# A change to a kernel

A Trainium2 kernel in raw Bass. Each change is traced through the code before it is run; then its result is given, and at the end why.

## The inputs

From the reference program:

~~~python
kernel_name = 'mk_hybrid_d1_jaxref_r8_fc5d6f'
~~~

The reference program's inputs, by name, type and shape:

~~~text
L0_attn_a_x: float32 [1, 2048, 128]
L0_attn_a_adaptive_scale: float32 [16]
L0_attn_a_Wq: float32 [1024, 128]
L0_attn_a_bq: float32 [1024]
L0_attn_a_Wk: float32 [1024, 128]
L0_attn_a_bk: float32 [1024]
L0_attn_a_Wv: float32 [1024, 128]
L0_attn_a_bv: float32 [1024]
L0_attn_a_Wo: float32 [128, 1024]
L0_attn_a_bo: float32 [128]
L0_attn_a_gamma: float32 [128]
L0_attn_a_beta: float32 [128]
L0_attn_b_w_aq: float32 [128, 8, 128]
L0_attn_b_w_ak: float32 [128, 8, 128]
L0_attn_b_w_av: float32 [128, 8, 128]
L0_attn_b_w_ao: float32 [8, 128, 128]
L0_ffn_W1: float32 [128, 512]
L0_ffn_b1: float32 [512]
L0_ffn_W2: float32 [512, 128]
L0_ffn_b2: float32 [128]
~~~

## The kernel

This version passes the check below. Parts that the changes do not touch are left out, as marked.

~~~python
from contextlib import ExitStack
import numpy as np
import concourse.bass as bass
from concourse import mybir
F32 = mybir.dt.float32
F32R = mybir.dt.float32r
F16 = mybir.dt.float16
I32 = mybir.dt.int32
ALU = mybir.AluOpType
ACT = mybir.ActivationFunctionType
X_AXIS = mybir.AxisListType.X
P = 128
T = 2048
D = 128
TILES = T // P
BLK = 512
BLOCKS = T // BLK
BT = BLK // P
EPS = 1e-5
HA, DA = 16, 64
SCALE_A = DA ** -0.5
ITER_A = HA // 2
UNITS_A = 2 * BLOCKS
STEPS_A = TILES // 2
G_A = UNITS_A * STEPS_A
SLOTS_A = 4
LAG_A = 3
PR_SLOTS = 3
HEAD_STEPS = (0, 4)
# ... lines 30 to 36 left out
HB, DB = 8, 128
# ... lines 38 to 45 left out
SLOTS_B = 4
PR_SLOTS_B = 3
INTER = 512
CH = INTER // P
SETTLE = [("y", 0), ("y", 1), ("y", 2), ("x", 0), ("x", 1), ("y", 3), ("x", 2), ("x", 3)]
SLOTS_LN = 8
LIFT = float(np.log(2.0 ** 8))
ROW_UNIT = 2.0 ** 15
# ... lines 54 to 56 left out
G_B = 2 * sum(steps_b(q) for q in range(BLOCKS))
def ring_items_a(ul, step, first, last):
    hs, qb = divmod(ul, BLOCKS)
# ... lines 60 to 69 left out
    if not (last and hs == 1) and qb < 3 and step in HEAD_STEPS:
        part = HEAD_STEPS.index(step)
# ... lines 72 to 103 left out
def ring_items_b(ul, step, first, last):
    hs, qb = divmod(ul, BLOCKS)
    items = []
    for item in ITEMS_OF_PLAN_B[qb, step]:
# ... lines 108 to 110 left out
        if item[0] in ("turned", "output") and first and ul == 0:
            continue
        items.append(item)
    if last and ul == UNITS_B - 1 and step in SETTLED_STEPS:
        items.append(("settled", SETTLED_STEPS.index(step)))
    return items
def target_unit(ul, target):
    hs, qb = divmod(ul, BLOCKS)
    return (hs + (target < qb)) * BLOCKS + target
def count_items(items_of, units, steps_of, last=False):
    return sum(len(items_of(ul, s, False, last)) for ul in range(units) for s in range(steps_of(ul)))
RING_A = count_items(ring_items_a, UNITS_A, lambda ul: STEPS_A)
# ... lines 123 to 129 stand in the diff
def number_items_a():
    table, n = {}, LEAD_A
    for it in range(ITER_A):
        for ul in range(UNITS_A):
            for step in range(STEPS_A):
                items = ring_items_a(ul, step, it == 0, it == ITER_A - 1)
                table[(it * UNITS_A + ul) * STEPS_A + step] = [(n + i, item) for i, item in enumerate(items)]
                n += len(items)
    assert n == END_A - 2
    return table
ITEMS_A = number_items_a()
def last_values_item(head):
    if head == 0:
        return BLOCKS + 1
    return max(n for g in range((head - 1) * BLOCKS * STEPS_A, head * BLOCKS * STEPS_A)
# ... lines 145 to 151 stand in the diff
            items_at[g].append((n, item))
            if item[0] == "rows":
                rows_of[it * UNITS_B + target_unit(ul, item[1])] = n
            elif item[0] == "values":
                values_of[it * 2 + ul // BLOCKS + 1] = n
            n += 1
    return items_at, rows_of, values_of, n
# ... lines 159 to 170 left out
def build(nc, x, adaptive_scale, Wq, bq, Wk, bk, Wv, bv, Wo, bo, gamma, beta,
          w_aq, w_ak, w_av, w_ao, W1, b1, W2, b2, rope_cos, rope_sin, out):
    ctx = ExitStack()
    with ctx:
        def sb(name, shape, dt=F32):
            return ctx.enter_context(nc.sbuf_tensor(name, shape, dt))
        def pb(name, shape):
            return ctx.enter_context(nc.psum_tensor(name, shape, F32))
        def sem(name):
            return ctx.enter_context(nc.semaphore(name))
        X = sb("X", [P, TILES, D])
        XN = sb("XN", [P, TILES, D])
        XNT = sb("XNT", [P, T])
        VP = sb("VP", [P, 2, TILES, VCOL], F16)
        PAB = sb("PAB", [P, TILES * VB])
        PBUF = sb("PBUF", [P, 3 * 2 * BLK])
# ... lines 187 to 192 stand in the diff
        b_up = sb("b_up", [P, 3 * HB])
        b_down = sb("b_down", [P, 3 * HB])
        exp_scale_b = sb("exp_scale_b", [P, HB])
        lifts_b = sb("lifts_b", [P, HB])
        RAW = sb("RAW", [P, 4 * HA * DA])
        PR = sb("PR", [P, 2, 2 * BLK])
        VF = sb("VF", [P, 2, BLK])
        F = sb("F", [P, 2, BLK])
        HS = sb("HS", [P, BLOCKS, BLK], F16)
        LS = sb("LS", [P, BLOCKS, BLK], F16)
# ... lines 203 to 214 left out
        AT = sb("AT", [P, BLK])
        AB = sb("AB", [P, BT, DB])
        SHARED = sb("SHARED", [P, max(HA * WCOL + HA + 8 * D + T, 2 * T + HB * D)])
# ... lines 218 to 221 left out
        bo_b = sb("bo_b", [P, D])
        gamma_b = sb("gamma_b", [P, D])
        beta_b = sb("beta_b", [P, D])
        b2_b = sb("b2_b", [P, D])
        b1c = sb("b1c", [P, CH])
        eps = sb("eps", [P, 1])
        stats = sb("stats", [P, BT, 6])
# ... lines 229 to 234 stand in the diff
        rden = sb("rden", [P, BT])
        ones_f = sb("ones_f", [P, P])
        bv_col = sb("bv_col", [P, HA // 2])
        vsum = sb("vsum", [P, 1])
# ... lines 239 to 242 left out
        KH16, KL16, QH16, QL16 = ([sb(f"{name}16_{i}", [P, T], F16) for i in range(2)]
# ... lines 244 to 256 left out
        QKB = SHARED[:, HA * WCOL:HA * WCOL + HA]
# ... lines 258 to 260 left out
        XH, XL = XNT[:, 0:T // 2].bitcast(F16), XNT[:, T // 2:T].bitcast(F16)
        COS = SHARED[:, 0:T]
        SIN = SHARED[:, T:2 * T]
        WAO = SHARED[:, 2 * T:2 * T + HB * D].rearrange("p (h c) -> p h c", c=D)
        WQKB = RAW[:, 0:HB * 2 * DB].rearrange("p (h a c) -> p h a c", a=2, c=DB)
        WVB = RAW[:, HB * 2 * DB:HB * 3 * DB].rearrange("p (h c) -> p h c", c=DB)
        half_ab = SLOTS_A * BLK
        PA = PAB[:, 0:half_ab].bitcast(F16).rearrange("p (s q) -> p s q", s=SLOTS_A)
        PB = PAB[:, half_ab:2 * half_ab].bitcast(F16).rearrange("p (s q) -> p s q", s=SLOTS_A)
        VBS = PAB[:, :].bitcast(F16).rearrange("p (a t c) -> p a t c", a=2, c=VB)
        w_scaled = PAB[:, half_ab:2 * half_ab].rearrange("p (h c) -> p h c", c=P)
        bv_wide = PAB[:, 0:8 * P].rearrange("p (j c) -> p j c", c=P)
        PRA = [PR[:, 0, :], PR[:, 1, :], VF[:, :, :].rearrange("p a q -> p (a q)")]
        PRB = [PR[:, 0, 0:BLK], PR[:, 0, BLK:2 * BLK], PBUF[:, 4 * BLK:5 * BLK]]
# ... lines 275 to 280 stand in the diff
        mask_raw = F[:, 0, 0:2 * P].rearrange("p (a c) -> p a c", a=2)
        ST = [pb(f"ST{i}", [P, 2 * BLK]) for i in range(2)]
        RING = [pb(f"RING{i}", [P, BLK]) for i in range(2)]
        OO = pb("OO", [P, 2 * BLK])
        O = [OO[:, 0:BLK], OO[:, BLK:2 * BLK]]
        RING3 = [RING[0], RING[1], O[1]]
        QUARTER = [ST[i // 2][:, (i % 2) * BLK:(i % 2 + 1) * BLK] for i in range(4)]
        SB = [QUARTER[0], QUARTER[1]]
        OB = [(O[0], QUARTER[2]), (O[1], QUARTER[2])]
        TURN_B = [O[0], QUARTER[0], QUARTER[1], O[0]]
        RING3B = [RING[0], RING[1], QUARTER[3]]
# ... lines 292 to 301 left out
        wb_high = sem("wb_high")
        wb_low = sem("wb_low")
        p_low_ready_b = sem("p_low_ready_b")
        vb_high = sem("vb_high")
        const_r = sem("const_r")
        chain = sem("chain")
        pchain = sem("pchain")
# ... lines 309 to 314 stand in the diff
        xnt_put = sem("xnt_put")
        xnt_ready = sem("xnt_ready")
        wt_put = sem("wt_put")
# ... lines 318 to 339 left out
        bweights = sem("bweights")
        hid_put = sem("hid_put")
        hid_ready = sem("hid_ready")
        ffn_put = sem("ffn_put")
# ... lines 344 to 347 left out
        def phase(n):
            s = Phase()
            s.ring_put = sem(f"ring_put_{n}")
            s.ring_taken = sem(f"ring_taken_{n}")
            s.rope_summed = sem(f"rope_summed_{n}")
            s.high_ready = sem(f"high_ready_{n}")
            s.operands_ready = sem(f"operands_ready_{n}")
# ... lines 355 to 361 left out
        sa, sbb = phase("a"), phase("b")
        def wait(eng, s, value):
            if not isinstance(value, int) or value > 0:
                eng.wait_ge(s, value)
        def move_queries(eng, hs, blk):
            q = slice(blk * BLK, (blk + 1) * BLK)
            high, low = HS[:, blk, :], LS[:, blk, :]
            for dst, src in ((QL16[hs][0:DA, q], high[0:DA, :]), (QL16[hs][DA:P, q], low[0:DA, :]),
                             (QH16[hs][DA:P, q], high[0:DA, :])):
                eng.dma_start(dst, src).then_inc(parts_moved[blk], 16)
        def move_keys(eng, hs, blk):
            q = slice(blk * BLK, (blk + 1) * BLK)
            high, low = HS[:, blk, :], LS[:, blk, :]
# ... lines 375 to 423 left out
        def _(pool):
            tick = [0]
            def link(ins):
                tick[0] += 1
                ins.then_inc(pchain, 1)
                pool.wait_ge(pchain, tick[0])
# ... lines 430 to 443 left out
            for i in range(2):
                pool.memset(QH16[i][0:DA, :], 0.0)
                link(pool.memset(KL16[i][0:DA, :], 0.0))
                ins = pool.memset(KL16[i][0:BT, :], ROW_UNIT)
            ins.then_inc(consts, 1)
            pool.memset(VP[:, :, :, 0:V1_AT], 1.0).then_inc(ones_set, 1)
            for i in range(4):
                pool.wait_ge(wh_ready, i + 1)
                pool.tensor_tensor(WL[:, i * 4:i * 4 + 4, 0:P], w_scaled[:, i * 4:i * 4 + 4, :],
                                   WH[:, i * 4:i * 4 + 4, 0:P], ALU.subtract).then_inc(wl_ready, 1)
# ... lines 454 to 456 left out
            pool.tensor_tensor(bv_wide, bv_col[:, :].unsqueeze(2).broadcast_to((P, 8, P)),
                               vup[:, 0:1].unsqueeze(2).broadcast_to((P, 8, P)), ALU.mult).then_inc(bv_ready, 1)
            def p_low(step, g):
                pool.wait_ge(sa.exps, g + 1)
                wait(pool, sa.pv, g - SLOTS_A + 1)
# ... lines 462 to 466 left out
            pool.tensor_tensor(XN[:, :, :], XN[:, :, :], bo_b[:, :].unsqueeze(1).broadcast_to((P, TILES, D)),
                               ALU.add).then_inc(xbo, 1)
            pool.tensor_tensor(X[:, :, :], X[:, :, :], beta_b[:, :].unsqueeze(1).broadcast_to((P, TILES, D)),
                               ALU.add).then_inc(xbo, 1)
# ... lines 471 to 473 left out
            def scale_weights_b(head):
# ... lines 475 to 479 left out
                pool.tensor_tensor(wb_tmp[:, head % 2, 2 * DB:3 * DB], WVB[:, head, :],
                                   b_up[:, at:at + 1].broadcast_to((P, DB)), ALU.mult).then_inc(wb_put, 1)
            def low_weights_b(head):
                pool.wait_ge(wb_high, head + 1)
                pool.tensor_tensor(WLB[:, head, :], wb_tmp[:, head % 2, :], WHB[:, head, :], ALU.subtract
                                   ).then_inc(wb_low, 1)
            for head in range(2):
                scale_weights_b(head)
            for b in range(BLOCKS):
                if b == 3:
                    for head in range(2):
                        low_weights_b(head)
                pool.wait_ge(y_applied, b + 1)
# ... lines 493 to 513 stand in the diff
                c0 = max(0, step - BT * (ul % BLOCKS)) * P
                pool.wait_ge(sbb.exps, g + 1)
                wait(pool, sbb.pv, g - SLOTS_B + 1)
                pool.tensor_tensor(PAL[:, g % SLOTS_B, c0:BLK], PRB[g % PR_SLOTS_B][:, c0:BLK],
                                   PAH[:, g % SLOTS_B, c0:BLK], ALU.subtract).then_inc(p_low_ready_b, 1)
                prepared = it * 2 + ul // BLOCKS + 2
                if prepared < HB and (ul % BLOCKS, step) == (2, 7):
                    scale_weights_b(prepared)
# ... lines 522 to 530 stand in the diff
                act.wait_ge(var_ready, n + 1)
                slot = n % SLOTS_LN
                act.activation(std[:, slot, :], meanvar[:, slot, :, 1], ACT.Sqrt, bias=eps[:, :]
                               ).then_inc(std_ready, 1)
            def transposed_block(n, bank):
                act.wait_ge(xnt_put, n + 1)
                b = n % BLOCKS
                act.activation(XNT[:, b * BLK:(b + 1) * BLK], bank, ACT.Copy).then_inc(xnt_ready, 1)
# ... lines 539 to 542 left out
            for half in range(2):
                act.activation(PAB[:, half * 8 * P:(half + 1) * 8 * P].rearrange("p (h c) -> p h c", c=P),
                               wqk_raw[:, half * 8:half * 8 + 8, :], ACT.Square, scale=16.0).then_inc(squared, 1)
# ... lines 546 to 548 left out
            def high_block(n, bank):
                act.wait_ge(xnt_put, n + 1)
                q = slice(n % BLOCKS * BLK, (n % BLOCKS + 1) * BLK)
                act.activation(XH[:, q], bank[:, :], ACT.Copy).then_inc(xh_ready, 1)
# ... lines 553 to 558 left out
            for b in range(2):
                high_block(2 + b, O[b])
                act.wait_ge(sa.ring_taken, b + 1)
                move_keys(act, 0, b)
            act.wait_ge(vscale_ready, 2)
            for i in range(2):
                act.wait_ge(wt_put, 4 + i + 1)
                act.activation(WH[:, i * 8:(i + 1) * 8, WV_AT:WCOL], QUARTER[i].rearrange("p (a c) -> p a c", c=DA),
                               ACT.Copy, scale=vup[:, 0:1]).then_inc(wv_high, 1)
            for b in range(2, BLOCKS):
                act.wait_ge(sa.ring_taken, b + 1)
                move_keys(act, 0, b)
            for i in range(2):
                act.wait_ge(wt_put, 6 + i + 1)
                act.activation(WoT[:, i * 4:i * 4 + 4, :], QUARTER[2 + i].rearrange("p (a c) -> p a c", c=P),
                               ACT.Copy, scale=vdown[:, 0:1]).then_inc(wt_act, 1)
            for g in range(ITER_A * G_A):
                u, step = divmod(g, STEPS_A)
                wait(act, p_low_ready, g - PR_SLOTS + 1)
                act.wait_ge(sa.scores, g + 1)
                head = u // BLOCKS
                scale = exp_scale[:, head:head + 1]
                act.activation(PRA[g % PR_SLOTS], ST[step % 2][:, :], ACT.Exp, scale=scale)
                wait(act, sa.pv, g - SLOTS_A + 1)
                act.activation(PA[:, step % SLOTS_A, :], ST[step % 2][:, :], ACT.Exp, scale=scale
                               ).then_inc(sa.exps, 1)
                if u == 1 and step in (1, 3, 5):
                    act.wait_ge(bweights, 48)
# ... lines 587 to 645 stand in the diff
                c0 = max(0, step - BT * qb) * P
                scale = exp_scale_b[:, head:head + 1]
                wait(act, p_low_ready_b, g - PR_SLOTS_B + 1)
                act.wait_ge(sbb.scores, g + 1)
                act.activation(PRB[g % PR_SLOTS_B][:, c0:BLK], SB[g % 2][:, c0:BLK], ACT.Exp, scale=scale)
                wait(act, sbb.pv, g - SLOTS_B + 1)
                act.activation(PAH[:, g % SLOTS_B, c0:BLK], SB[g % 2][:, c0:BLK], ACT.Exp, scale=scale
                               ).then_inc(sbb.exps, 1)
                for n, item in ITEMS_B[g]:
                    if item[0] == "values":
                        values_high_b(1 - hs, item[1], RING3B[n % 3], n)
                if head + 2 < HB and (qb, step) == (2, 10):
                    high_weights_b(head + 2)
                if g == len(PLACES_B) - TILES + 3:
# ... lines 660 to 666 stand in the diff
            deviations(4 * BLOCKS + 2)
            relus(1, 0)
            deviations(4 * BLOCKS + 3)
            relus(1, 1)
            for b in range(2, BLOCKS):
                last_block(b)
                relus(1, b)
        @block.vector
        def _(dve):
            tick = [0]
            def link(ins):
                ins.then_inc(chain, 1)
                tick[0] += 1
                dve.wait_ge(chain, tick[0])
            def statistics(n, b, src):
                for i in range(BT):
                    ins = dve.bn_stats(stats[:, i, :], src[:, b * BT + i, :])
                link(ins)
                for i in range(BT):
                    ins = dve.bn_aggr(meanvar[:, n % SLOTS_LN, i, :], stats[:, i, :])
                ins.then_inc(var_ready, 1)
            def normalise(n, b, src=X, signal=xn_ready):
                slot = n % SLOTS_LN
                dve.wait_ge(std_ready, n + 1)
                dve.reciprocal(rstd[:, slot, :], std[:, slot, :]).then_inc(rstd_ready, 1)
                dve.wait_ge(rstd_ready, n + 1)
                for i in range(BT):
                    ins = dve.tensor_scalar(XN[:, b * BT + i, :], src[:, b * BT + i, :], meanvar[:, slot, i, 0:1],
                                            rstd[:, slot, i:i + 1], ALU.subtract, ALU.mult)
                ins.then_inc(signal, 1)
# ... lines 697 to 752 left out
            def low_block(count, b, bank):
                dve.wait_ge(xh_ready, count)
                q = slice(b * BLK, (b + 1) * BLK)
                dve.tensor_tensor(XL[:, q], bank[:, :], XH[:, q], ALU.subtract).then_inc(xnt_ready, 1)
# ... lines 757 to 764 left out
            def take_projected_a(head, blk, bank, item):
                dve.wait_ge(sa.ring_put, item + 1)
                wait(dve, parts_moved[blk], head * MOVES * 16)
                bias = QKB[:, head:head + 1]
# ... lines 769 to 800 left out
            def take_turned(s, bank, item):
                dve.wait_ge(s.ring_put, item + 1)
                dve.tensor_copy(AT[:, :], bank[:, :]).then_inc(s.ring_taken, 1)
# ... lines 804 to 808 left out
            def sum_squares_b(i):
                dve.wait_ge(b_squared, i + 1)
                src = PBUF[:, i * 8 * DB:(i + 1) * 8 * DB].rearrange("p (h c) -> p h c", c=DB)
# ... lines 812 to 840 left out
            def normalise_a(ul, units_done):
                hs, qb = divmod(ul, BLOCKS)
                dve.wait_ge(sa.pv, units_done * STEPS_A)
                o = O[0][:, 0:BT * V2_AT].rearrange("p (q c) -> p q c", c=V2_AT)
                link(dve.reciprocal(rden[:, :], o[:, :, 0]))
                dve.tensor_tensor(A2[:, qb * BT:(qb + 1) * BT, hs * DA:(hs + 1) * DA], o[:, :, V1_AT:V2_AT],
                                  rden[:, :].unsqueeze(2).broadcast_to((P, BT, DA)), ALU.mult
                                  ).then_inc(a2_ready, 1)
# ... lines 849 to 865 left out
            dve.tensor_tensor(bo_b[:, :], bo_b[:, :], QUARTER[2][:, 0:D], ALU.add).then_inc(bo_ready, 1)
# ... lines 867 to 875 left out
            for g in range(ITER_A * G_A):
# ... lines 877 to 882 left out
                for n, item in ITEMS_A[g]:
# ... lines 884 to 897 left out
                    else:
                        take_output(sa, bank, n, XN, (qb - 1) % BLOCKS)
            def settle(*places):
                for i in places:
                    what, b = SETTLE[i]
                    if what == "x":
                        a = X[:, b * BT:(b + 1) * BT, :]
                        dve.wait_ge(y_ready, b + 1)
                        link(dve.tensor_tensor(a, a, XN[:, b * BT:(b + 1) * BT, :], ALU.add))
                    else:
# ... lines 908 to 936 stand in the diff
                wait(dve, sbb.operands_ready, index - 1)
                s, r = j % 2, bank
                q = slice(j // 2 * BLK, (j // 2 + 1) * BLK)
                half = DB // 2
                dve.tensor_tensor(F[:, s, :], r[:, :], COS[:, q], ALU.mult)
                dve.tensor_tensor(SWAP[0:half, s, :], r[half:P, :], SIN[0:half, q], ALU.mult)
                dve.tensor_tensor(SWAP[half:P, s, :], r[0:half, :], SIN[half:P, q], ALU.mult
                                  ).then_inc(sbb.ring_taken, 1)
            def normalise_b(ul, steps_done):
# ... lines 946 to 949 left out
                link(dve.reciprocal(rden[:, 3:4], fourth[:, 0:1]))
                dve.tensor_scalar(AB[:, 3, :], fourth[:, V1B_AT:V2B_AT], rden[:, 3:4], None, ALU.mult
                                  ).then_inc(sbb.fourth_taken, 1)
                dve.tensor_tensor(AB[:, 0:3, :], o[:, :, V1B_AT:V2B_AT],
                                  rden[:, 0:3].unsqueeze(2).broadcast_to((P, 3, DB)), ALU.mult
                                  ).then_inc(sbb.o_taken, 1)
            def take_values_b(hs, part, bank, item, count):
                dve.wait_ge(vb_high, count)
# ... lines 958 to 986 stand in the diff
                n = ROWS_LEAD_B + 1 + i
                take_max(sbb, RING3B[n % 3], n, qt, c, BLK if c < 1 else (qt + 1) * P, 2, i == 2 * BT - 1, 0)
            take_rows(sbb, RING3B[(LEAD_B - 1) % 3], LEAD_B - 1, MROW[0:BT, 1, :])
            def last_ln(b):
                dve.wait_ge(var_ready, 4 * BLOCKS + b)
                statistics(4 * BLOCKS + b, b, X)
            def take_settled(b, bank, item):
                dve.wait_ge(sbb.ring_put, item + 1)
                dve.tensor_copy(XNT[:, b * BLK:(b + 1) * BLK], bank[:, :]).then_inc(sbb.ring_taken, 1)
            for g, (it, ul, step) in enumerate(PLACES_B):
# ... lines 997 to 999 left out
                if place == 1:
                    dve.wait_ge(sbb.ring_taken, output_of_last_head_b(1) + 1)
# ... lines 1002 to 1028 left out
            dve.wait_ge(sbb.ring_taken, n)
# ... lines 1030 to 1034 left out
            dve.wait_ge(sbb.ring_taken, n + 2)
# ... lines 1036 to 1040 left out
        def _(pe):
            def turn_block(n, b, bank):
                for i in range(BT):
                    ins = pe.transpose(bank[:, i * P:(i + 1) * P], XN[:, b * BT + i, :], ident[:, :])
# ... lines 1045 to 1048 left out
            for i in range(8):
# ... lines 1050 to 1065 left out
                src = (wqk_raw, wqk_raw, wqk_raw, wqk_raw, wv_raw, wv_raw, wo_raw, wo_raw)[i]
                at = (i if i < 4 else i % 2) * 4
                for j in range(4):
                    ins = pe.transpose(bank[:, j * P:(j + 1) * P], src[:, at + j, :], ident[:, :])
                ins.then_inc(wt_put, 1)
            def claim(s, item):
                wait(pe, s.ring_taken, item - 2)
# ... lines 1073 to 1082 left out
            def values_a(half, item, head):
# ... lines 1084 to 1086 left out
                for t in range(8):
# ... lines 1088 to 1091 left out
                    ins = pe.matmul(bank, XL[:, m], wh, start=False, stop=True)
# ... lines 1093 to 1116 left out
            def turned(s, bank, item, src, units_done):
# ... lines 1118 to 1120 left out
                for i in range(BT):
                    ins = pe.transpose(bank[:, i * P:(i + 1) * P], src[:, i, :], ident[:, :])
                ins.then_inc(s.ring_put, 1)
            def output(s, bank, item, w, turned_item):
                claim(s, item)
                pe.wait_ge(s.ring_taken, turned_item + 1)
                for i in range(BT):
                    ins = pe.matmul(bank[:, i * D:(i + 1) * D], AT[:, i * P:(i + 1) * P], w, start=True, stop=True)
# ... lines 1129 to 1142 left out
            for j in range(8):
                ins = pe.matmul(QUARTER[2][:, 0:D], bv_wide[:, j, :], WoT[:, j, :], start=(j == 0), stop=(j == 7))
# ... lines 1145 to 1152 left out
            def pv_a(g, j):
# ... lines 1154 to 1160 left out
                for qt in range(BT):
                    at = j * BLK + qt * P
                    high, low = PA[:, step % SLOTS_A, at:at + P], PB[:, step % SLOTS_A, at:at + P]
# ... lines 1164 to 1167 left out
                    ins = pe.matmul(o, low, v[:, 0:V2_AT], start=False, stop=(m == TILES - 1),
# ... lines 1169 to 1171 left out
            def output_a(item, turned_item, pair):
                claim_a(item)
                pe.wait_ge(sa.ring_taken, turned_item + 1)
                for i in range(BT):
                    ins = pe.matmul(RING3[item % 3][:, i * D:(i + 1) * D], AT[:, i * P:(i + 1) * P], WoT[:, pair, :],
                                    start=True, stop=True)
                ins.then_inc(sa.ring_put, 1)
            def turned_a(item, qb, units_done):
                claim_a(item)
                pe.wait_ge(a2_ready, units_done)
                for i in range(BT):
                    ins = pe.transpose(RING3[item % 3][:, i * P:(i + 1) * P], A2[:, qb * BT + i, :], ident[:, :])
# ... lines 1184 to 1204 left out
            for g in range(ITER_A * G_A):
# ... lines 1206 to 1212 left out
                for j in range(2):
# ... lines 1214 to 1216 left out
                    ins = pe.matmul(tile, KL16[hs][:, keys], QH16[hs][:, q], start=False, stop=True)
# ... lines 1218 to 1241 left out
            def hidden_part(r, b, j):
                wait(pe, hid_ready, (r * BLOCKS + b - 1) * CH + j + 1)
                pe.matmul(QUARTER[j], W1s[:, j * P:(j + 1) * P], XNT[:, b * BLK:(b + 1) * BLK], start=True,
                          stop=True).then_inc(hid_put, 1)
            def hidden(r, b):
                pe.wait_ge(xnt_ready, BLOCKS + b + 1 if r == 0 else 3 * BLOCKS + b - 1)
                for j in range(CH):
                    hidden_part(r, b, j)
            def turn_x(n):
                pe.wait_ge(xn_ready, n + 1)
                wait(pe, xnt_ready, n)
                turn_block(n, n % BLOCKS, O[0])
            def ffn_out(r, b):
                wait(pe, x_ready, r * BLOCKS + b)
                pe.wait_ge(hid_ready, (r * BLOCKS + b + 1) * CH)
                for i in range(BT):
                    for j in range(CH):
                        ins = pe.matmul(O[1][:, i * D:(i + 1) * D], HID[b % 2][:, j, i * P:(i + 1) * P],
                                        W2s[:, j, :], start=(j == 0), stop=(j == CH - 1))
                ins.then_inc(ffn_put, 1)
# ... lines 1262 to 1272 left out
            def project_b(j, bank, item, head):
                claim(sbb, item)
                pe.wait_ge(wb_low, head + 1)
                q = slice(j // 2 * BLK, (j // 2 + 1) * BLK)
                w = slice(j % 2 * DB, (j % 2 + 1) * DB)
                pe.matmul(bank[:, :], WHB[:, head, w], XH[:, q], start=True, stop=False)
                pe.matmul(bank[:, :], WLB[:, head, w], XH[:, q], start=False, stop=False)
                pe.matmul(bank[:, :], WHB[:, head, w], XL[:, q], start=False, stop=True).then_inc(sbb.ring_put, 1)
            def values_b(part, bank, item, head):
                claim(sbb, item)
                pe.wait_ge(wb_low, head + 1)
                wh, wl = WHB[:, head, 2 * DB:3 * DB], WLB[:, head, 2 * DB:3 * DB]
                for t in range(BT):
                    m = slice((part * BT + t) * P, (part * BT + t + 1) * P)
                    v = bank[:, t * DB:(t + 1) * DB]
                    pe.matmul(v, XH[:, m], wh, start=True, stop=False)
                    pe.matmul(v, XH[:, m], wl, start=False, stop=False)
                    ins = pe.matmul(v, XL[:, m], wh, start=False, stop=True)
                ins.then_inc(sbb.ring_put, 1)
            def max_b(hs, qb, i, c, bank, item, head):
                if (i, c) == (0, 0):
                    pe.wait_ge(sbb.operands_ready, head * 2 * BLOCKS + 2 * (qb + 1))
                claim(sbb, item)
                width = BLK if c < qb else (i + 1) * P
                at = qb * BLK + i * P
                if c == qb:
                    pe.matmul(bank[:, i * P:(i + 1) * P], mask_ident[:, :], later_keys[:, :], start=True, stop=True)
                pe.matmul(bank[:, 0:width], QH16[hs][:, at:at + P], KH16[hs][:, c * BLK:c * BLK + width],
                          start=(c < qb), stop=True, skip_group_check=True).then_inc(sbb.ring_put, 1)
# ... lines 1302 to 1324 stand in the diff
            def scores_b(g):
                it, ul, step = PLACES_B[g]
                hs, qb = divmod(ul, BLOCKS)
                if step == 0:
                    pe.wait_ge(sbb.ring_taken, ROWS_OF_B[it * UNITS_B + ul] + 1)
                wait(pe, sbb.exps, g - 1)
                keys = slice(step * P, (step + 1) * P)
# ... lines 1332 to 1343 left out
            def pv_b(g, half):
                it, ul, step = PLACES_B[g]
                hs, qb = divmod(ul, BLOCKS)
                if half == 0:
                    if step == 0:
                        pe.wait_ge(sbb.ring_taken, VALUES_OF_B[it * 2 + hs] + 1)
                        wait(pe, sbb.o_taken, it * UNITS_B + ul - 1)
                    pe.wait_ge(p_low_ready_b, g + 1)
                v = VBS[:, hs, step, :]
                for qt in range(max(2 * half, step - BT * qb), 2 * half + 2):
                    if step == 0 and qt == 3:
                        wait(pe, sbb.fourth_taken, it * UNITS_B + ul)
# ... lines 1356 to 1358 left out
                    high, low = PAH[:, g % SLOTS_B, tile], PAL[:, g % SLOTS_B, tile]
# ... lines 1360 to 1363 left out
                    ins = pe.matmul(o, low, v[:, 0:V2B_AT], start=False, stop=(step == BT * qb + qt),
                                    skip_group_check=True)
                if half == 1:
                    ins.then_inc(sbb.pv, 1)
            def settled_b(item, b):
                claim(sbb, item)
                pe.wait_ge(xn_ready, 3 * BLOCKS + b + 1)
                for i in range(BT):
                    ins = pe.transpose(RING3B[item % 3][:, i * P:(i + 1) * P], XN[:, b * BT + i, :], ident[:, :])
                ins.then_inc(sbb.ring_put, 1)
# ... lines 1374 to 1441 left out
def rope_tables():
    half = DB // 2
# ... lines 1444 to 1465 left out
~~~

## The check

Each version is built for the chip and then run in the instruction-level simulator with its race detector on. The run must end, and the outputs must be finite and agree with the reference within bounds. A version can fail by a data race, a semaphore race, a deadlock, NaN or inf, wrong values, a read of memory that it has not written, or a refusal by the build. The simulator fills memory that was never written with NaN and refuses most reads of bytes that still belong to an earlier tile.

## Change 1, to the kernel above

~~~diff
--- before.py
+++ after.py
@@ -123,7 +123,9 @@
 RING_A_LAST = count_items(ring_items_a, UNITS_A, lambda ul: STEPS_A, last=True)
 LEAD_A = BLOCKS + 2 + 16 + 1 + 4
 ROWS_LEAD = BLOCKS + 2 + 16
-ROWS_LEAD_B = 3 * BLOCKS + BT
+PROJECT_AT = (0, 4, 9, 14)
+VALUES_AT = (8, 13, 18, 19)
+ROWS_LEAD_B = 5 * BLOCKS + BT
 LEAD_B = ROWS_LEAD_B + 1 + 2 * BT + 1
 SKIP = 2
 END_A = LEAD_A - SKIP + 1 + (ITER_A - 1) * RING_A + RING_A_LAST + 2
@@ -145,7 +147,7 @@
                for n, item in ITEMS_A[g] if item[0] == "values")
 PLACES_B = [(it, ul, step) for it in range(ITER_B) for ul in range(UNITS_B) for step in range(steps_b(ul % BLOCKS))]
 def number_items_b():
-    items_at, rows_of, values_of, n = {}, {0: ROWS_LEAD_B, 1: LEAD_B - 1}, {0: 3 * BLOCKS - 1}, LEAD_B
+    items_at, rows_of, values_of, n = {}, {0: ROWS_LEAD_B, 1: LEAD_B - 1}, {0: VALUES_AT[BLOCKS - 1]}, LEAD_B
     for g, (it, ul, step) in enumerate(PLACES_B):
         items_at[g] = []
         for item in ring_items_b(ul, step, it == 0, it == ITER_B - 1):
@@ -187,6 +189,7 @@
         WHB = sb("WHB", [P, HB, 3 * DB], F16)
         WLB = sb("WLB", [P, HB, 3 * DB], F16)
         wb_tmp = sb("wb_tmp", [P, 2, 3 * DB])
+        swapped_b = sb("swapped_b", [P, 2, 2, DB], F16)
         b_sums = sb("b_sums", [P, 3 * HB])
         b_bound = sb("b_bound", [P, 3 * HB])
         b_exp = sb("b_exp", [P, 3 * HB])
@@ -229,6 +232,7 @@
         meanvar = sb("meanvar", [P, SLOTS_LN, BT, 2])
         std = sb("std", [P, SLOTS_LN, BT])
         rstd = sb("rstd", [P, SLOTS_LN, BT])
+        shift = sb("shift", [P, SLOTS_LN, BT])
         maxes = sb("maxes", [P, BT, BLOCKS])
         negmax = sb("negmax", [P, BT])
         negparts = sb("negparts", [P, BT])
@@ -275,6 +279,9 @@
         PAH = PBUF[:, 0:2 * BLK].bitcast(F16).rearrange("p (s q) -> p s q", s=SLOTS_B)
         PAL = PBUF[:, 2 * BLK:4 * BLK].bitcast(F16).rearrange("p (s q) -> p s q", s=SLOTS_B)
         SWAP = PR[:, 1, :].rearrange("p (s q) -> p s q", s=2)
+        HSF = HS[:, :, :].rearrange("p a q -> p (a q)").bitcast(F32).rearrange("p (s q) -> p s q", s=2)
+        F_LEAD = [F[:, 0, :], F[:, 1, :], VF[:, 0, :], VF[:, 1, :]]
+        SWAP_LEAD = [SWAP[:, 0, :], SWAP[:, 1, :], HSF[:, 0, :], HSF[:, 1, :]]
         HID = [VP[:, :, :, :].rearrange("p a t c -> p (a t c)")[:, 0:2 * CH * BLK].bitcast(F32),
                PAB[:, 0:CH * BLK]]
         HID = [h.rearrange("p (j q) -> p j q", j=CH) for h in HID]
@@ -309,6 +316,9 @@
         var_ready = sem("var_ready")
         std_ready = sem("std_ready")
         rstd_ready = sem("rstd_ready")
+        shift_ready = sem("shift_ready")
+        swapped_ready = sem("swapped_ready")
+        xb2 = sem("xb2")
         y_applied = sem("y_applied")
         y_ready = sem("y_ready")
         xn_ready = sem("xn_ready")
@@ -493,21 +503,33 @@
                 y = XN[:, b * BT:(b + 1) * BT, :]
                 pool.tensor_tensor(y, y, gamma_b[:, :].unsqueeze(1).broadcast_to((P, BT, D)), ALU.mult
                                    ).then_inc(y_ready, 1)
-            def rope_sum_b(j, item):
+            def add_b2(r, b):
+                pool.wait_ge(xn_ready, (1 + 2 * r) * BLOCKS + b + 1)
+                a = X[:, b * BT:(b + 1) * BT, :]
+                pool.tensor_tensor(a, a, b2_b[:, :].unsqueeze(1).broadcast_to((P, BT, D)), ALU.add).then_inc(xb2, 1)
+            half = DB // 2
+            pool.wait_ge(wb_low, 1)
+            for part, src in enumerate((WHB, WLB)):
+                two = src[:, 0, 0:2 * DB].rearrange("p (a c) -> p a c", c=DB)
+                pool.tensor_copy(swapped_b[:, part, :, 0:half], two[:, :, half:DB])
+                pool.tensor_copy(swapped_b[:, part, :, half:DB], two[:, :, 0:half]).then_inc(swapped_ready, 1)
+            for b in range(BLOCKS):
+                add_b2(0, b)
+            def rope_sum_b(j, item, f, swap):
                 pool.wait_ge(sbb.ring_taken, item + 1)
-                s = j % 2
-                pool.tensor_tensor(F[:, s, :], F[:, s, :], SWAP[:, s, :], ALU.add).then_inc(sbb.rope_summed, 1)
-            def low_b(hs, j, index):
+                pool.tensor_tensor(f, f, swap, ALU.add).then_inc(sbb.rope_summed, 1)
+            def low_b(hs, j, index, f):
                 q = slice(j // 2 * BLK, (j // 2 + 1) * BLK)
                 high, low = ((QH16, QL16), (KH16, KL16))[j % 2]
                 pool.wait_ge(sbb.high_ready, index + 1)
-                pool.tensor_tensor(low[hs][:, q], F[:, j % 2, :], high[hs][:, q], ALU.subtract
+                pool.tensor_tensor(low[hs][:, q], f, high[hs][:, q], ALU.subtract
                                    ).then_inc(sbb.operands_ready, 1)
             for b in range(BLOCKS):
+                for i in range(2):
+                    j = 2 * b + i
+                    rope_sum_b(j, PROJECT_AT[b] + 2 * i + 1, F_LEAD[j % 4], SWAP_LEAD[j % 4])
                 for j in (2 * b, 2 * b + 1):
-                    rope_sum_b(j, j)
-                for j in (2 * b, 2 * b + 1):
-                    low_b(0, j, j)
+                    low_b(0, j, j, F_LEAD[j % 4])
             pool.wait_ge(x_ready, BLOCKS)
             pool.memset(VBS[:, :, :, 0:V1B_AT], 1.0).then_inc(ones_set, 1)
             for g, (it, ul, step) in enumerate(PLACES_B):
@@ -522,9 +544,11 @@
                 if prepared < HB and (ul % BLOCKS, step) == (3, 0):
                     low_weights_b(prepared)
                 for head, n, j in projects_before(g, 1):
-                    rope_sum_b(j, n)
+                    rope_sum_b(j, n, F[:, j % 2, :], SWAP[:, j % 2, :])
                 for head, n, j in projects_before(g, 4):
-                    low_b((head + 1) % 2, j, (head + 1) * 2 * BLOCKS + j)
+                    low_b((head + 1) % 2, j, (head + 1) * 2 * BLOCKS + j, F[:, j % 2, :])
+            for b in range(BLOCKS):
+                add_b2(1, b)
         @block.scalar
         def _(act):
             def deviations(n):
@@ -587,59 +611,96 @@
                     part = slice(step // 2 * 8 * DB, (step // 2 + 1) * 8 * DB)
                     act.activation(PBUF[:, part], RAW[:, part], ACT.Square, scale=float(np.sqrt(D))
                                    ).then_inc(b_squared, 1)
+            def relu(r, b, j):
+                n = (r * BLOCKS + b) * CH + j
+                act.wait_ge(hid_put, n + 1)
+                wait(act, ffn_put, r * BLOCKS + b - 1)
+                act.activation(HID[b % 2][:, j, :], QUARTER[j], ACT.Relu, bias=b1c[:, j:j + 1]
+                               ).then_inc(hid_ready, 1)
             def relus(r, b):
                 for j in range(CH):
-                    n = (r * BLOCKS + b) * CH + j
-                    act.wait_ge(hid_put, n + 1)
-                    wait(act, ffn_put, r * BLOCKS + b - 1)
-                    act.activation(HID[b % 2][:, j, :], QUARTER[j], ACT.Relu, bias=b1c[:, j:j + 1]
-                                   ).then_inc(hid_ready, 1)
+                    relu(r, b, j)
             def high_weights_b(head):
                 act.wait_ge(wb_put, head + 1)
                 act.activation(WHB[:, head, :], wb_tmp[:, head % 2, :], ACT.Copy).then_inc(wb_high, 1)
-            for i in range(3):
-                deviations(BLOCKS + i)
+            def normalise(n, b, src, signal):
+                slot = n % SLOTS_LN
+                act.wait_ge(shift_ready, n - BLOCKS + 1)
+                for i in range(BT):
+                    ins = act.activation(XN[:, b * BT + i, :], src[:, b * BT + i, :], ACT.Identity,
+                                         bias=shift[:, slot, i:i + 1], scale=rstd[:, slot, i:i + 1])
+                ins.then_inc(signal, 1)
+            def normalise_settled(i):
+                what, b = SETTLE[i]
+                normalise(BLOCKS + i, b, *((XN, y_applied) if what == "y" else (X, xn_ready)))
+            deviations(BLOCKS)
+            deviations(BLOCKS + 1)
+            normalise_settled(0)
+            deviations(BLOCKS + 2)
+            normalise_settled(1)
+            normalise_settled(2)
             for head in range(2):
                 high_weights_b(head)
-            for i in range(3, 5):
-                deviations(BLOCKS + i)
+            deviations(BLOCKS + 3)
+            deviations(BLOCKS + 4)
+            normalise_settled(3)
+            deviations(BLOCKS + 5)
+            normalise_settled(4)
             transposed_block(BLOCKS, O[0][:, :])
-            for i in range(5, 7):
-                deviations(BLOCKS + i)
+            deviations(BLOCKS + 6)
+            normalise_settled(5)
+            normalise_settled(6)
             transposed_block(BLOCKS + 1, O[0][:, :])
-            deviations(BLOCKS + 7)
             act.wait_ge(fw_in, 48)
             relus(0, 0)
+            deviations(BLOCKS + 7)
             transposed_block(BLOCKS + 2, O[0][:, :])
+            normalise_settled(7)
             relus(0, 1)
             transposed_block(BLOCKS + 3, O[0][:, :])
             relus(0, 2)
             deviations(3 * BLOCKS)
-            relus(0, 3)
+            relu(0, 3, 0)
+            normalise(3 * BLOCKS, 0, X, xn_ready)
+            for j in range(1, CH):
+                relu(0, 3, j)
             deviations(3 * BLOCKS + 1)
-            def high_part_b(hs, j, index, scores_before):
+            def high_part_b(hs, j, index, scores_before, f):
                 act.wait_ge(sbb.rope_summed, index + 1)
                 wait(act, sbb.scores, scores_before)
                 q = slice(j // 2 * BLK, (j // 2 + 1) * BLK)
                 high = (QH16, KH16)[j % 2]
-                act.activation(high[hs][:, q], F[:, j % 2, :], ACT.Copy).then_inc(sbb.high_ready, 1)
-            high_block(2 * BLOCKS, TURN_B[0])
-            deviations(3 * BLOCKS + 2)
-            high_block(2 * BLOCKS + 1, TURN_B[1])
-            high_block(2 * BLOCKS + 2, TURN_B[2])
-            for j in range(2):
-                high_part_b(0, j, j, 0)
-            deviations(3 * BLOCKS + 3)
-            high_block(2 * BLOCKS + 3, TURN_B[3])
-            for j in range(2, 2 * BLOCKS):
-                high_part_b(0, j, j, 0)
+                act.activation(high[hs][:, q], f, ACT.Copy).then_inc(sbb.high_ready, 1)
             def values_high_b(hs, part, bank, item):
                 act.wait_ge(sbb.ring_put, item + 1)
                 act.activation(VBS[:, hs, part * BT:(part + 1) * BT, V1B_AT:V2B_AT],
                                bank[:, :].rearrange("p (t c) -> p t c", c=DB), ACT.Copy).then_inc(vb_high, 1)
-            for part in range(BLOCKS):
-                n = 2 * BLOCKS + part
+            def lead_part(j):
+                high_part_b(0, j, j, 0, F_LEAD[j % 4])
+            def lead_values(part):
+                n = VALUES_AT[part]
                 values_high_b(0, part, RING3B[n % 3], n)
+            high_block(2 * BLOCKS, TURN_B[0])
+            normalise(3 * BLOCKS + 1, 1, X, xn_ready)
+            deviations(3 * BLOCKS + 2)
+            normalise(3 * BLOCKS + 2, 2, X, xn_ready)
+            high_block(2 * BLOCKS + 1, TURN_B[1])
+            lead_part(0)
+            lead_part(1)
+            deviations(3 * BLOCKS + 3)
+            high_block(2 * BLOCKS + 2, TURN_B[2])
+            normalise(3 * BLOCKS + 3, 3, X, xn_ready)
+            lead_part(2)
+            lead_values(0)
+            lead_part(3)
+            high_block(2 * BLOCKS + 3, TURN_B[3])
+            lead_part(4)
+            lead_values(1)
+            lead_part(5)
+            lead_part(6)
+            lead_values(2)
+            lead_values(3)
+            lead_part(7)
             for g, (it, ul, step) in enumerate(PLACES_B):
                 hs, qb = divmod(ul, BLOCKS)
                 head = it * 2 + hs
@@ -660,7 +721,8 @@
                     for b in range(2):
                         deviations(4 * BLOCKS + b)
                 for phead, n, j in projects_before(g, 3):
-                    high_part_b((phead + 1) % 2, j, (phead + 1) * 2 * BLOCKS + j, phead * (G_B // 2))
+                    high_part_b((phead + 1) % 2, j, (phead + 1) * 2 * BLOCKS + j, phead * (G_B // 2),
+                                F[:, j % 2, :])
             def last_block(b):
                 act.wait_ge(xnt_put, 3 * BLOCKS + b - 1)
                 act.activation(XNT[:, b * BLK:(b + 1) * BLK], O[0][:, :], ACT.Copy).then_inc(xnt_ready, 1)
@@ -908,29 +970,36 @@
                         dve.wait_ge(sa.ring_taken, END_A if b == 3 else END_A - 2)
                     dve.wait_ge(var_ready, BLOCKS + i)
                     statistics(BLOCKS + i, b, X if what == "x" else XN)
-            def normalise_settled(i):
-                what, b = SETTLE[i]
-                normalise(BLOCKS + i, b, *((XN, y_applied) if what == "y" else (X, xn_ready)))
-            settle(0, 1, 2)
-            for i in range(3):
-                normalise_settled(i)
+            def scale_and_shift(n):
+                slot = n % SLOTS_LN
+                dve.wait_ge(std_ready, n + 1)
+                dve.reciprocal(rstd[:, slot, :], std[:, slot, :]).then_inc(rstd_ready, 1)
+                dve.wait_ge(rstd_ready, n + 1)
+                dve.scalar_tensor_tensor(shift[:, slot, :], meanvar[:, slot, :, 0], -1.0, rstd[:, slot, :],
+                                         ALU.mult, ALU.mult).then_inc(shift_ready, 1)
+            settle(0, 1)
+            scale_and_shift(BLOCKS)
+            settle(2)
+            scale_and_shift(BLOCKS + 1)
+            scale_and_shift(BLOCKS + 2)
+            normalise_a(UNITS_A - 1, ITER_A * UNITS_A)
             settle(3)
-            normalise_a(UNITS_A - 1, ITER_A * UNITS_A)
-            normalise_settled(3)
+            take_turned(sa, RING3[(END_A - 2) % 3], END_A - 2)
             settle(4)
-            take_turned(sa, RING3[(END_A - 2) % 3], END_A - 2)
-            normalise_settled(4)
+            scale_and_shift(BLOCKS + 3)
             take_output(sa, RING3[(END_A - 1) % 3], END_A - 1, XN, BLOCKS - 1)
-            settle(5, 6)
-            normalise_settled(5)
-            normalise_settled(6)
+            settle(5)
+            scale_and_shift(BLOCKS + 4)
+            settle(6)
+            scale_and_shift(BLOCKS + 5)
+            scale_and_shift(BLOCKS + 6)
             settle(7)
-            normalise_settled(7)
+            scale_and_shift(BLOCKS + 7)
             def take_ffn(r, b):
+                dve.wait_ge(xb2, r * BLOCKS + b + 1)
                 dve.wait_ge(ffn_put, r * BLOCKS + b + 1)
                 a = X[:, b * BT:(b + 1) * BT, :]
-                link(dve.tensor_tensor(a, a, O[1][:, :].rearrange("p (a c) -> p a c", c=D), ALU.add))
-                dve.tensor_tensor(a, a, b2_b[:, :].unsqueeze(1).broadcast_to((P, BT, D)), ALU.add
+                dve.tensor_tensor(a, a, O[1][:, :].rearrange("p (a c) -> p a c", c=D), ALU.add
                                   ).then_inc(x_ready, 1)
             def take_projected_b(j, bank, item, index):
                 dve.wait_ge(sbb.ring_put, item + 1)
@@ -958,29 +1027,45 @@
                 v = VBS[:, hs, part * BT:(part + 1) * BT, :]
                 dve.tensor_tensor(v[:, :, V2B_AT:VB], bank[:, :].rearrange("p (t c) -> p t c", c=DB),
                                   v[:, :, V1B_AT:V2B_AT], ALU.subtract).then_inc(sbb.ring_taken, 1)
-            for b in range(BLOCKS):
+            def settle_ffn(b):
                 take_ffn(0, b)
                 dve.wait_ge(x_ready, b + 1)
                 dve.wait_ge(var_ready, 3 * BLOCKS + b)
                 statistics(3 * BLOCKS + b, b, X)
-                if b == 2:
-                    dve.wait_ge(bweights, 16 * 6)
-                if b >= 2:
-                    low_block(BLOCKS + b - 1, b - 2, TURN_B[b - 2])
-                    for j in (2 * b - 4, 2 * b - 3):
-                        take_projected_b(j, RING3B[j % 3], j, j)
-                if b != 1:
-                    for i in ((0,), (), (1, 2), (3,))[b]:
-                        normalise(3 * BLOCKS + i, i)
-            for b in range(2, BLOCKS):
-                low_block(BLOCKS + b + 1, b, TURN_B[b])
-                for j in (2 * b, 2 * b + 1):
-                    take_projected_b(j, RING3B[j % 3], j, j)
-            for part in range(BLOCKS):
-                n = 2 * BLOCKS + part
+                scale_and_shift(3 * BLOCKS + b)
+            def take_block_b(b):
+                for i in range(2):
+                    j, item = 2 * b + i, PROJECT_AT[b] + 2 * i
+                    q = slice(b * BLK, (b + 1) * BLK)
+                    dve.wait_ge(sbb.ring_put, item + 1)
+                    wait(dve, sbb.operands_ready, j - 3)
+                    dve.tensor_tensor(F_LEAD[j % 4], RING3B[item % 3][:, :], COS[:, q], ALU.mult
+                                      ).then_inc(sbb.ring_taken, 1)
+                    dve.wait_ge(sbb.ring_put, item + 2)
+                    dve.tensor_tensor(SWAP_LEAD[j % 4], RING3B[(item + 1) % 3][:, :], SIN[:, q], ALU.mult
+                                      ).then_inc(sbb.ring_taken, 1)
+            def take_lead_values(part):
+                n = VALUES_AT[part]
                 take_values_b(0, part, RING3B[n % 3], n, part + 1)
+            settle_ffn(0)
+            settle_ffn(1)
+            low_block(BLOCKS + 1, 0, TURN_B[0])
+            settle_ffn(2)
+            dve.wait_ge(bweights, 16 * 6)
+            take_block_b(0)
+            low_block(BLOCKS + 2, 1, TURN_B[1])
+            settle_ffn(3)
+            low_block(BLOCKS + 3, 2, TURN_B[2])
+            take_block_b(1)
+            take_lead_values(0)
+            low_block(BLOCKS + 4, 3, TURN_B[3])
+            take_block_b(2)
+            take_lead_values(1)
+            take_block_b(3)
+            take_lead_values(2)
+            take_lead_values(3)
             for i in range(BT):
-                n = 3 * BLOCKS + i
+                n = 5 * BLOCKS + i
                 take_max(sbb, RING3B[n % 3], n, i, 0, (i + 1) * P, 1, i == BT - 1, 0)
             take_rows(sbb, RING3B[ROWS_LEAD_B % 3], ROWS_LEAD_B, MROW[0:BT, 0, :])
             for i, (qt, c) in enumerate(max_items_b(1)):
@@ -1302,23 +1387,39 @@
             def turn_x_b(b):
                 pe.wait_ge(xn_ready, 2 * BLOCKS + b + 1)
                 turn_block(2 * BLOCKS + b, b, TURN_B[b])
+            def project_lead(b):
+                pe.wait_ge(xnt_ready, 2 * BLOCKS + b + 1)
+                q = slice(b * BLK, (b + 1) * BLK)
+                for i in range(2):
+                    item = PROJECT_AT[b] + 2 * i
+                    project_b(2 * b + i, RING3B[item % 3], item, 0)
+                    claim(sbb, item + 1)
+                    bank = RING3B[(item + 1) % 3]
+                    high, low = swapped_b[:, 0, i, :], swapped_b[:, 1, i, :]
+                    pe.matmul(bank[:, :], high, XH[:, q], start=True, stop=False)
+                    pe.matmul(bank[:, :], low, XH[:, q], start=False, stop=False)
+                    pe.matmul(bank[:, :], high, XL[:, q], start=False, stop=True).then_inc(sbb.ring_put, 1)
+            def values_lead(part):
+                n = VALUES_AT[part]
+                values_b(part, RING3B[n % 3], n, 0)
             turn_x(8)
             ffn_out(0, 2)
-            for b in range(BLOCKS):
-                pe.wait_ge(xnt_ready, 2 * BLOCKS + b + 1)
-                for j in (2 * b, 2 * b + 1):
-                    project_b(j, RING3B[j % 3], j, 0)
-                if b == 0:
-                    ffn_out(0, 3)
-                    turn_x_b(1)
-                    turn_x_b(2)
-                if b == 1:
-                    turn_x_b(3)
-            for part in range(BLOCKS):
-                n = 2 * BLOCKS + part
-                values_b(part, RING3B[n % 3], n, 0)
+            pe.wait_ge(hid_ready, BLOCKS * CH)
+            pe.wait_ge(swapped_ready, 2)
+            project_lead(0)
+            turn_x_b(1)
+            ffn_out(0, 3)
+            turn_x_b(2)
+            project_lead(1)
+            values_lead(0)
+            turn_x_b(3)
+            project_lead(2)
+            values_lead(1)
+            project_lead(3)
+            values_lead(2)
+            values_lead(3)
             for i in range(BT):
-                n = 3 * BLOCKS + i
+                n = 5 * BLOCKS + i
                 max_b(0, 0, i, 0, RING3B[n % 3], n, 0)
             rows(sbb, RING3B[ROWS_LEAD_B % 3], ROWS_LEAD_B, 0)
             pe.wait_ge(ones_set, 2)
~~~

### Trace

1. The diff in order.
 - Ring constants: `PROJECT_AT`, `VALUES_AT`, `ROWS_LEAD_B` 16→24, `values_of` seeded with item 19.
 - New SBUF: `swapped_b` (1 KiB per partition), `shift` (128 B).
 - Views: `HSF` over HS, `F_LEAD` over F and VF, `SWAP_LEAD` over SWAP and HSF.
 - Semaphores: `shift_ready`, `swapped_ready`, `xb2`.
 - Pool: `add_b2`, swapped weight copies, lead rope sums with four slots.
 - ACT: `normalise` moved here, lead reordered, `relu` split out.
 - DVE: `scale_and_shift`, `take_ffn` without b2, `take_block_b`, new order.
 - PE: `project_lead`, a second projection into the ring, new order.

2. Item numbering. Blocks take 0-3, 4-7, 9-12 and 14-17; values take 8, 13, 18 and 19. That is 0..19 with no gap. Maxes use `5 * BLOCKS + i` = 20..23 and the rows item is 24 = `ROWS_LEAD_B`. PE order is project 0, 1, values 0, project 2, values 1, project 3, values 2, 3; DVE takes in the same order. `claim` waits for `item - 2`, so item n-3 in the same bank is already taken. Numbering agrees.

3. Is the second projection the old swap? Old code had `SWAP[0:half] = r[half:P] * SIN[0:half]` and its mirror. `swapped_b[..., 0:half]` takes weight columns `half:DB` and vice versa, so bank row c holds r[(c+64) mod 128], multiplied by `SIN[:, q]`. Same terms. The high/low triple is also the same as in `project_b`. DVE has one PSUM and one SBUF operand, which is legal.

4. Who writes `swapped_b` before PE? Pool waits `wb_low` 1, which follows `wb_high` 1, so WHB and WLB of head 0 are complete. Each part's second copy increments `swapped_ready`, and PE waits 2. The first copy carries no increment, but each Q7 core runs its share in order and completion needs all cores, so the second copy's completion covers the first. No reader precedes `project_lead(0)`.

5. First ring use of QUARTER[3] (item 2). It held hidden part 3 of block 3, read by `relu`. `pe.wait_ge(hid_ready, BLOCKS * CH)` = 16 is reached only after that read; it also covers QUARTER[0] and [1] for `turn_x_b(1)` and `(2)`. `turn_x_b(3)` reuses O[0]; `project_lead(0)` already waited `xnt_ready` 9, which `low_block` 0 sets after both engines read O[0]. Banks are covered.

6. Layer-norm counts. `scale_and_shift` runs for n=4..11 and then 12..15, giving `shift_ready` 1..8 and 9..12; ACT waits `n - BLOCKS + 1`, so n=4→1, n=11→8, n=15→12. `rstd_ready` waits n+1 as before. shift = -mean*rstd, and Identity(scale*x+bias) gives (x-mean)*rstd; bias and scale are [P,1] fp32 operands. Slot reuse: n=12 writes slot 4, and DVE first waits `std_ready` 13, which ACT issues after all settled normalisations. Last-LN slots 0..3 follow n=8..11 likewise.

7. Settled phase for deadlock. DVE: settle 0,1 (var 6); ACT sqrt 4, 5; DVE shift 4; ACT normalise 0, sqrt 6 (settle 2 gives var 7). DVE shifts 5 and 6 then let ACT normalise 1 and 2. `settle(3)` needs `y_ready` 1, from Pool after `y_applied` 1. `settle(4)` needs 2. Shift 7 needs `std_ready` 8, after `high_weights_b`, whose inputs Pool scaled earlier. `settle(5)` is y3, after `take_output`, so END_A is taken. `settle(7)` needs `y_ready` 4: Pool needs `wb_high` 2 and normalise of index 5; both precede. ACT then enters `relus(0, 0)` before sqrt 11, needing only `xnt_ready` 5 through PE. The PE order of turns here is left out, but the old ACT order already ran `relus(0, 0)` before transposed block 6. Progress holds.

8. FFN into lead. `settle_ffn(0)` shift 12 needs sqrt 12, after `relus(0, 2)`, which needs `ffn_put` 1. PE's `ffn_out(0, 1)` needs `x_ready` 1, signalled before that shift. ACT `relu(0, 3, 0)` needs `ffn_put` 2, then normalise 12 lets `turn_x(8)` go. DVE takes block 0's items after `settle_ffn(2)`; `ffn_out(0, 2)` precedes `project_lead(0)` on PE. `ffn_out(0, 3)` needs `x_ready` 3, which is already set. Sqrt 15 needs `settle_ffn(3)`, which needs low block 1, from `high_block(9)`, already behind ACT.

9. Middle and last lead trips. ACT `high_block(11)` follows `lead_part(3)`; `turn_x_b(3)` follows `values_lead(0)`, whose claim needs 6 taken items; DVE reaches 8 with `take_block_b(1)` without ACT beyond `high_block(10)`. For j=4, DVE waits `operands_ready` 1 (slot 0's `low_b` done); j=7 waits 4, slot 3's. ACT `lead_values(2)` needs item 18, claimed at 16 taken; DVE takes 14..17 on `operands_ready` 3 and 4 only. `lead_part(7)` then runs. No cycle.

10. Four-slot aliases. VF was PRA[2]; its last reader, Pool's `p_low`, precedes the last P@V, which DVE awaits in `normalise_a` through `sa.pv`. HS viewed as fp32 is 4·512 f16 = 1024 fp32 = 2·512, correct. HS feeds DMAs into QH16/QL16 and the keys, which phase-A scores consumed. Any other phase-B alias of VF or HS would be in lines left out.

11. VBS shares PAB with HID[1]. Does `lead_values(0)` write while `ffn_out(0, 3)` reads? ACT waits `ring_put` 9, and PE issues item 8 after `ffn_out(0, 3)`; matmuls complete in program order by the Trainium skill's TensorE page. The memset still waits `x_ready` 4. XH/XL over XNT are likewise written after `turn_x(8)`, behind the hidden matmuls.

12. b2 moved to Pool. `add_b2(0, b)` waits `xn_ready` 5+b, after ACT's read of X[b]; DVE adds the FFN only after `xb2`. The sum differs only by rounding. r=1 waits 13+b, and `take_ffn(1, b)` waits `xb2` 5+b; Pool's main loop does not depend on that FFN. X is ordered. Who loads `b2_b`, and does Pool see that DMA finish? Its load and Pool's constant waits are left out. Pool reads `bo_b`, `gamma_b` and `beta_b`, but the wait is not printed.

13. Increments from two engines. `xn_ready` 5..12 come from ACT. DVE's first four precede the `var_ready` chain, and its later ones follow `xh_ready` 8, which ACT issues after normalise 15. `xnt_ready` 9 follows `xh_ready` 5 from ACT. Ordered. `LEAD_B` 26→34 changes later banks, but every printed use takes n % 3; the tail is left out.

14. Weighing: no printed line yields a fault. The riskiest new access is the lead writing VF/HS slots, closed by `wait(dve, sbb.operands_ready, j - 3)` for reuse and by `normalise_a`'s `sa.pv` wait for first use. Residual doubt lies in the unseen `b2_b` load wait and the tail banks; if one fails, a data race would be the likely form. The forecast is a pass.

Verdict before the run: it passes the check (chance of passing: 75 in 100).

### Result

The version passed the check. It also gave the right result on a Trainium2 chip.

## Why change 1 passed

A near version failed with a data race:

~~~text
RaceCondition: Single-core race (core 0)
READ(WLB) without proper synchronization with prior op WRITE(WLB) which is Pool instruction #549, but this READ is only synchronized with Pool instructions through #548.
Prior Instruction I-2174 :  PL TensorTensor wait:S[wb_high]>=1 out=[dt.float16@WLB_set:[[3072, 128], [1, 384]]] in=[dt.float32@wb_tmp_set:[[768, 128], [1, 384]], dt.float16@WHB_set:[[3072, 128], [1, 384]]] op=AluOpType.subtract  update:S[wb_low]++1
Current Instruction I-2181 :  PL TensorCopy out=[dt.float16@swapped_b_set+256:[[512, 128], [128, 2], [1, 64]]] in=[dt.float16@WLB_set+64:[[3072, 128], [128, 2], [1, 64]]] 
~~~

From that version to this one:

~~~diff
--- before.py
+++ after.py
@@ -509,4 +509,5 @@
                 pool.tensor_tensor(a, a, b2_b[:, :].unsqueeze(1).broadcast_to((P, BT, D)), ALU.add).then_inc(xb2, 1)
             half = DB // 2
+            pool.wait_ge(wb_low, 1)
             for part, src in enumerate((WHB, WLB)):
                 two = src[:, 0, 0:2 * DB].rearrange("p (a c) -> p a c", c=DB)
~~~

The change adds Pool copies that read `WHB` and `WLB` of head 0. `WHB` is written by ACT, and Pool already waits for it in `low_weights_b` through `wb_high`. `WLB` is written by Pool itself, by the subtract that ends in `.then_inc(wb_low, 1)`. The easy mistake is to take Pool's program order as enough for that read.

The line that keeps it right is `pool.wait_ge(wb_low, 1)` before the `swapped_b` loop. The near version differs only by lacking it. Its message names the pair: the prior op is the `TensorTensor` with `wait:S[wb_high]>=1` that writes `WLB` and updates `S[wb_low]++1`; the current one is the `TensorCopy` from `WLB_set+64` to `swapped_b_set+256`, the `part` 1 copy into `0:half`. The read was ordered only "through #548", one short of the writer, #549.

The rule is in the message, and the Trainium skill's GPSIMD page supports the care: consecutive Pool instructions are not a barrier between cores. Here all printed operands cover 128 partitions, so each core reads partitions that it wrote itself; whether the near version would go wrong on a chip is not run.

The trace in hindsight. The forecast was right. Step 4 decided it: it quoted the `wb_low` wait and closed the `WLB` read with it. Step 14 ranked another access, the VF/HS slots, as riskiest. Step 4's note that each core runs its share in order bears on the two copies' completion, not on the read, which rests on the wait. The pass settles for the simulator the open doubts that rested on left-out lines: the `b2_b` load in step 12, the tail banks after `LEAD_B` went from 26 to 34 in step 13, the turns in step 7 and other aliases of VF or HS in step 10.

To carry over. When a change adds a Pool instruction that reads what an earlier Pool instruction wrote, look for a wait on the writer's own semaphore before it, or on one raised after it, as `low_b` waits on `sbb.high_ready` before it reads what `rope_sum_b` wrote; the checker did not accept program order alone for this read.
